# A change to a kernel

A Trainium2 kernel in raw Bass. Each change is traced through the code before it is run; then its result is given, and at the end why.

## The inputs

From the reference program:

~~~python
kernel_name = 'mk_decoder_preln_d1_seqx_r2_07b9dd'
~~~

The reference program's inputs, by name, type and shape:

~~~text
x: float32 [2, 2048, 512]
ctx_1024: float32 [2, 154, 512]
L0_attn_w_qkv: float32 [512, 1536]
L0_attn_proj_matrix: float32 [16, 32, 128]
L0_attn_w_out: float32 [512, 512]
L0_attn_b_out: float32 [512]
L0_xattn_Wq: float32 [512, 512]
L0_xattn_bq: float32 [512]
L0_xattn_Wk: float32 [512, 512]
L0_xattn_bk: float32 [512]
L0_xattn_Wv: float32 [512, 512]
L0_xattn_bv: float32 [512]
L0_xattn_Wo: float32 [512, 512]
L0_xattn_bo: float32 [512]
L0_ffn_router_w: float32 [512, 8]
L0_ffn_w_gate: float32 [8, 512, 256]
L0_ffn_w_up: float32 [8, 512, 256]
L0_ffn_w_down: float32 [8, 256, 512]
L0_ffn_ws_gate: float32 [512, 512]
L0_ffn_ws_up: float32 [512, 512]
L0_ffn_ws_down: float32 [512, 512]
~~~

## The kernel

This version passes the check below. Parts that the changes do not touch are left out, as marked.

~~~python
import itertools
from contextlib import ExitStack
import concourse.bass as bass
import numpy as np
from concourse import mybir
F32 = mybir.dt.float32
F32R = mybir.dt.float32r
BF16 = mybir.dt.bfloat16
ALU = mybir.AluOpType
ACT = mybir.ActivationFunctionType
AX = mybir.AxisListType
P = 128
# ... lines 13 to 18 left out
HG = P // HD
G = H // HG
# ... lines 21 to 27 left out
E = 8
TOP = 6
FE = 256
UNITS = E + 2
FT = FE // P
UNIT = 2 * C * FE + FT * D
MULS = 7
# ... lines 35 to 71 left out
def decoder_kernel(nc, a, out):
# ... lines 73 to 82 left out
    w_dram = nc.dram_tensor("w_scratch", [UNITS, FT, P, 7, 2, 2 * P], F32).ap()
    with ExitStack() as whole:
# ... lines 85 to 93 left out
        with ExitStack() as places:
# ... lines 95 to 99 left out
            first.wg = place("wg", [P, FT, MULS, 2, 2 * P], F32R)
# ... lines 101 to 136 left out
def project(nc, a, NBLK, BLK, x_blk, q_dram, ident, f_w, k3, q_in, q_out, kv_w, ks_w, w_kv, first_heads, half,
# ... lines 138 to 197 left out
    with ExitStack() as ctx:
# ... lines 199 to 240 left out
        with nc.Block() as block:
# ... lines 242 to 326 left out
            def _(act):
# ... lines 328 to 330 left out
                def take(key):
# ... lines 332 to 336 left out
                    elif kind == "V":
# ... lines 338 to 340 left out
                    else:
# ... lines 342 to 345 left out
                        elif kind == "K":
# ... lines 347 to 355 left out
                def feature(key):
# ... lines 357 to 360 left out
                    elif key == ("F", 0):
# ... lines 362 to 392 left out
            def _(dve):
# ... lines 394 to 458 left out
                def take_all(keys):
                    for key in keys:
                        if key[1] == "KV":
                            kv_out(key[0])
                        elif key[1] == "KS":
                            ks_out(key[0])
                        elif key[1] != "V":
# ... lines 466 to 513 left out
            def _(pe):
                def bank_free(key):
# ... lines 516 to 518 left out
                    elif n >= 0:
                        pe.wait_ge(dve_read, DVE_AT[JOBS[n]])
                def piece(key, lo, hi):
# ... lines 522 to 526 left out
                    for n in range(lo, hi):
# ... lines 528 to 530 left out
                        elif kind == "KV":
                            mm = nc.tensor.transpose(out[:, n * P:(n + 1) * P], kv_sum[:, n * P:(n + 1) * P], ident[:])
                        elif kind == "KS":
# ... lines 534 to 549 left out
                def ready(key):
# ... lines 551 to 553 left out
                    elif kind == "KV":
                        pe.wait_ge(kv_taken, m + 1)
                    elif kind != "KS":
# ... lines 557 to 625 left out
def attend_linear(nc, a, NBLK, BLK, x_blk, q_dram, x1_dram, xq_dram, ident, f_w, q3, q_in, q_out, xq_out, kv_w, ks_w, qp,
# ... lines 627 to 650 left out
    with ExitStack() as ctx:
# ... lines 652 to 700 left out
        with nc.Block() as block:
# ... lines 702 to 774 left out
            def _(act):
# ... lines 776 to 797 left out
                def turned(i, t):
                    if t == 0 and i:
                        act.wait_ge(xq_full, G * i)
                    elif t == 0:
# ... lines 802 to 1045 left out
def attend_cross(nc, a, NB, BLK, x1_dram, xq_dram, x2_dram, x3_dram, xq_out, x2_out, x3_out, ident, half, stage, first):
# ... lines 1047 to 1078 left out
    with ExitStack() as ctx:
# ... lines 1080 to 1124 left out
        norm_hi, norm_lo, mx_in = sem("norm_hi"), sem("norm_lo"), sem("mx_in")
# ... lines 1126 to 1128 left out
        K_COLS = 2 * G * KW
        rough = (num[:].rearrange("p g t -> p (g t)"), stage[:, 2 * C * D:3 * C * D])
        k_nat = [t[:, 0:K_COLS].bitcast(F32R).rearrange("p (s g k) -> p s g k", s=2, g=G) for t in rough]
        v_tmp = [t[:, K_COLS:K_COLS + D] for t in rough]
        spread_raw = xn[:, 0].rearrange("p (g n) -> p g n", g=G)
        K_DMAS = 3 * HG
        def key_rows(b, r, j):
            return k_w[r * HD:(r + 1) * HD, b, j].rearrange("p g k -> p (g k)").bitcast(F32)
        def key_source(b, s, j):
            return k_nat[b][j * HD:(j + 1) * HD, s].rearrange("p g k -> p (g k)").bitcast(F32)
        def context_of(b):
            return ctx_t if b else first.ctx
        def bank_of(*key):
            return bank[POS[key] % BANKS]
        def slot_of(i, g):
            return (G * i + g) % QRING
        def first_sources():
            return [a_rows(stage, 0, 0, 0), a_rows(stage, 0, 0, 1)] + [first.sums[:, k] for k in range(4)] + \
                [a_rows(stage, 0, 1, 1)]
        with nc.Block() as block:
            @block.sync
            def _(sp):
                def load_context(b):
                    sp.dma_start(ctx_t[:], a["ctxT"][b].rearrange("(c p) n -> p c n", p=P)).then_inc(ctx_in, 16)
                def load_q(i, g):
                    n = G * i + g
                    if n >= QRING:
                        sp.wait_ge(s_full, SU * (n - QRING + 1))
                    if i == NBLK - 1 and g == 0:
                        for landed in xq_out:
                            sp.wait_ge(landed, 32 * NBLK)
                    src = xq_dram[i].rearrange("s (j d) (g t) -> s d g j t", j=HG, g=G)
                    for r, s in enumerate((HI, LO, HI)):
                        sp.dma_start(q3[r * HD:(r + 1) * HD, n % QRING].bitcast(F32), src[s, :, g]).then_inc(q_in[n % QRING], 16)
                def place_keys(b, js):
                    sp.wait_ge(dve_read, DVE_AT[(b, "CK", G - 1)])
                    if b:
                        sp.wait_ge(k_row, NB)
                    for r, s in enumerate((HI, HI, LO)):
                        for j in js:
                            sp.dma_start(key_rows(b, r, j), key_source(b, s, j)).then_inc(k_in, 16)
                def stores(i):
                    sp.wait_ge(dve_read, DVE_AT[(i, "O", TT - 1)])
                    sp.dma_start(x2_dram[i], x[:].rearrange("p t d -> p (t d)")).then_inc(x2_out, 16)
                    sp.wait_ge(act_read, ACT_AT[(i, "T", TT - 1)])
                    sp.dma_start(x3_dram[i], x3[:].rearrange("p g t -> p (g t)")).then_inc(x3_out, 16)
                def load_x(i):
                    if i:
                        sp.wait_ge(x2_out, 16 * i)
                        sp.wait_ge(xn_set, TT * i)
                    sp.dma_start(x[:].rearrange("p t d -> p (t d)"), x1_dram[i]).then_inc(x_in, 16)
# ... lines 1180 to 1192 stand in the diff
                for i in range(NBLK):
                    for n in (4 * i + 6, 4 * i + 7, 4 * i + 8, 4 * i + 9):
                        if n < G * NBLK:
                            load_q(n // G, n % G)
                    if i % BLK == 0 and i + BLK < NBLK:
                        load_context(i // BLK + 1)
                    if FETCH(i):
                        place_keys(i // BLK + 1, range(HG))
                    if i == NBLK - 2:
                        sp.wait_ge(dve_read, DVE_AT[(NB - 1, "CV", 1)])
                        sp.wait_ge(k_in, 16 * K_DMAS * NB)
                        for part in range(FT):
                            sp.dma_start(unit_slot(stage, part).rearrange("p (c n) -> p c n", n=P),
                                         unit_part(a["units"], 0, part)).then_inc(next_in, 16)
                        sp.dma_start(unit_slot(stage, FT), unit_part(a["units"], 0, FT)).then_inc(next_in, 16)
                        sp.wait_ge(v_set, 2 * NB)
                        sp.wait_ge(x3_out, 16 * 2)
                        for n in range(X3_SLOTS):
                            sp.dma_start(x3_slot(stage, n), x3_part(x3_dram, n)).then_inc(next_in, 16)
                    if i == NBLK - 1:
                        sp.wait_ge(s_full, SU * G * NBLK)
                        sp.dma_start(first.x_last[:], x3_part(x3_dram, X3_SLOTS)).then_inc(first.sems["x_in"], 16)
                        sp.dma_start(first.r_raw[:], a["router"].rearrange("(c p) n -> p c n", p=P))\
                            .then_inc(first.sems["const_in"], 16)
                    if i:
                        stores(i - 1)
                        load_x(i)
                stores(NBLK - 1)
            @block.gpsimd
            def _(pool):
                nc.gpsimd.memset(mxp[:], 0.0).then_inc(zero_set, 1)
                pool.wait_ge(zero_set, 1)
                for b in range(NB):
                    if b:
                        pool.wait_ge(filled, POS[(0, "CV", 1)] + 1)
                        pool.wait_ge(k_row, b)
                    nc.gpsimd.memset(k_w[K3:ROWS, b].bitcast(F32), -1.0).then_inc(k_row, 1)
                pool.wait_ge(k_row, NB)
                pool.wait_ge(late_in, 64)
                nc.gpsimd.tensor_copy(spread[:], spread_raw).then_inc(spread_set, 1)
                def reciprocal_low(i, n):
                    cols = slice(n * TB // 2, (n + 1) * TB // 2)
                    pool.wait_ge(rec_hi, 2 * i + n + 1)
                    nc.gpsimd.tensor_tensor(rec[:, LO, cols], den[:, 1, cols], rec[:, HI, cols].bitcast(F32),
                                            ALU.subtract).then_inc(rec_set, 1)
                def add_bias(i, t):
                    if t == 0:
                        pool.wait_ge(x_in, 16 * (i + 1))
                    nc.gpsimd.tensor_tensor(x[:, t], x[:, t], bias[:], ALU.add).then_inc(xb_set, 1)
                def normalised_low(i):
                    for g in range(G):
# ... lines 1244 to 1261 left out
                def first_low(js):
                    sources = first_sources()
                    for j in js:
# ... lines 1265 to 1295 left out
            def _(act):
# ... lines 1297 to 1325 left out
                def turned(i, tiles=range(TT)):
                    for t in tiles:
                        if t == 0 and i:
                            act.wait_ge(x3_out, 16 * i)
                        elif t == 0:
# ... lines 1331 to 1335 left out
                def maxima_out(i):
                    act.wait_ge(filled, POS[(i, "MT")] + 1)
                    if i:
                        act.wait_ge(mx_in, 16 * G * i)
                    nc.scalar.copy(mxt[:], bank_of(i, "MT")[0:H, :]).then_inc(act_read, 1)
                    act.wait_ge(act_read, ACT_AT[(i, "MT")])
                    for g in range(G):
                        act.dma_start(q3[K3:ROWS, slot_of(i, g)].bitcast(F32).rearrange("p j t -> p (j t)"),
                                      mxt[g * HG:(g + 1) * HG].bitcast(F32)).then_inc(mx_in, 16)
# ... lines 1345 to 1526 left out
            def _(pe):
                def bank_free(*key):
# ... lines 1529 to 1531 left out
                    elif n >= 0:
# ... lines 1533 to 1569 left out
                def score(i, g, j):
                    n = SU * (G * i + g)
                    if g == 0 and j == 0:
                        if i % BLK == 0:
                            pe.wait_ge(k_row, i // BLK + 1)
                        pe.wait_ge(mx_in, 16 * G * (i + 1))
# ... lines 1576 to 1740 left out
def experts(nc, a, NB, BLK, x2_dram, x3_dram, w_dram, x2_out, x3_out, out_bat, ident,
            stage, first):
    HALVES = NB * BLK // 2
    STEPS = HALVES * UNITS
# ... lines 1745 to 1749 left out
    ROUTER = {UNITS * h - 3: h for h in range(1, HALVES)}
    FIRST = lambda n: n < STEPS and n % UNITS == 0
# ... lines 1752 to 1760 left out
    def done(n, f, j):
        return 2 * MULS * n + MULS * f + j + 1
    with ExitStack() as ctx:
# ... lines 1764 to 1769 left out
        sb("place_wg", [P, FT * MULS * 2 * 2 * P])
# ... lines 1771 to 1776 left out
        xb = sb("xb", [P, MULS, 2, 2 * TB], F32R)
# ... lines 1778 to 1791 left out
        share = sb("share", [P, HALVES * NT, UNITS])
# ... lines 1793 to 1801 left out
        x_hi, x_lo = sem("x_hi"), sem("x_lo")
# ... lines 1803 to 1820 left out
        with nc.Block() as block:
            @block.sync
            def _(sp):
                def load_part(n, part, landed):
                    sp.dma_start(unit_slot(stage, part).rearrange("p (c n) -> p c n", n=P) if part < FT
                                 else unit_slot(stage, part), unit_part(a["units"], n % UNITS, part)).then_inc(landed, 16)
                def keep_weights(n, f):
                    sp.wait_ge(w_lo, done(n, f, MULS - 1))
                    sp.wait_ge(w_out, 16 * (FT * n + f))
                    sp.dma_start(w_dram[n, f], wg[:, f].bitcast(F32)).then_inc(w_out, 16)
                def fetch_weights(n, f, p):
                    e, (lo, hi) = n % UNITS, PARTS[p]
# ... lines 1833 to 1835 left out
                def load_tokens(half):
                    sp.wait_ge(x_lo, MULS * half)
# ... lines 1838 to 1845 left out
                def store(half, k):
                    sp.wait_ge(d_taken, POS[("D", UNITS * (half + 1) - 1, (1 - k) * TT + TT - 1)] + 1)
                    first = (2 * half + k) % BLK * TT
                    sp.dma_start(out_bat[2 * half // BLK][:, first:first + TT], acc[:, k * TT:(k + 1) * TT])\
                        .then_inc(out_done, 16)
                sp.dma_start(pick[:], a["pick"]).then_inc(late_in, 16)
                sp.dma_start(lower[:], a["lower"]).then_inc(late_in, 16)
                sp.wait_ge(x2_out, 16 * NB * BLK)
                sp.wait_ge(x3_out, 16 * NB * BLK)
                load_acc(0, 1)
                load_acc(0, 0)
                for n in range(STEPS):
                    half = n // UNITS
                    if n + 1 < STEPS:
                        kept = n + 1 >= UNITS
                        if n < UNITS:
                            keep_weights(n, 0)
                        if kept:
                            fetch_weights(n + 1, 0, 0)
                            fetch_weights(n + 1, 0, 1)
                        else:
                            load_part(n + 1, 0, w_in[0])
                        if FIRST(n) and n:
                            store(half - 1, 1)
                            load_acc(half, 1)
                        if n < UNITS:
                            keep_weights(n, 1)
                        if not kept:
                            load_part(n + 1, 1, w_in[1])
                        sp.wait_ge(wd_lo, FT * (n + 1))
                        load_part(n + 1, FT, d_in)
                        if kept:
                            fetch_weights(n + 1, 1, 0)
                            fetch_weights(n + 1, 1, 1)
                        if FIRST(n) and n:
                            store(half - 1, 0)
                            load_acc(half, 0)
                    if n % UNITS == 3 and half + 1 < HALVES:
                        load_tokens(half + 1)
                store(HALVES - 1, 1)
                store(HALVES - 1, 0)
                sp.wait_ge(out_done, 16 * 2 * HALVES)
            @block.gpsimd
            def _(pool):
                def weight_sums(n, f):
                    a11, a12, a21, a22 = [a_rows(stage, f, row, half) for row in range(2) for half in range(2)]
                    s1, s2, s4, s3 = [sums[:, k] for k in range(4)]
                    at = 4 * (FT * n + f)
                    if n:
                        pool.wait_ge(w_in[f], 16 * n)
                    pool.wait_ge(w_lo, done(n, f, -1))
                    nc.gpsimd.tensor_tensor(s1, a21, a22, ALU.add).then_inc(sum_set, 1)
                    pool.wait_ge(sum_set, at + 1)
                    nc.gpsimd.tensor_tensor(s2, s1, a11, ALU.subtract).then_inc(sum_set, 1)
                    pool.wait_ge(sum_set, at + 2)
# ... lines 1901 to 1910 stand in the diff
                def down_low(n):
                    for f in range(FT):
                        cols = slice(f * D, (f + 1) * D)
                        pool.wait_ge(wd_hi, FT * n + f + 1)
                        nc.gpsimd.tensor_tensor(wd[:, n % 2, LO, cols], d_raw[:, cols], wd[:, n % 2, HI, cols].bitcast(F32),
                                                ALU.subtract).then_inc(wd_lo, 1)
                def product(n, f):
                    pool.wait_ge(silu_set, active(n, f, 1))
                    pool.wait_ge(up1, FT * n + f + 1)
                    if n:
                        pool.wait_ge(ht_lo, 4 * (n - 1) + HT_ORDER[(f, 1)] + 1)
                    nc.gpsimd.tensor_tensor(h[:, f, 1], g[:, f, 1], up[:], ALU.mult).then_inc(h1_set, 1)
# ... lines 1923 to 1930 stand in the diff
                    product(n, 0)
                    if n + 1 < UNITS:
                        weight_sums(n + 1, 0)
                        weights_low(n + 1, 0)
                    product(n, 1)
            @block.scalar
            def _(act):
                def weight_high(n, f, j):
                    if j in (2, 3, 4, 5):
                        act.wait_ge(sum_set, 4 * (FT * n + f) + j - 1)
                    elif n:
                        act.wait_ge(w_in[f], 16 * n)
                    if n:
                        act.wait_ge(mul, done(n - 1, f, j))
                        act.wait_ge(w_out, 16 * (FT * (n - 1) + f + 1))
                    source = sums[:, j - 2] if j in (2, 3, 4, 5) else a_rows(stage, f, j // 6, (0, 1, 0, 0, 0, 0, 1)[j])
                    nc.scalar.copy(wg[:, f, j, HI], source).then_inc(w_hi, 1)
                def down_high(n):
                    if n:
                        act.wait_ge(d_in, 16 * n)
                    if n >= 2:
                        act.wait_ge(d_full, POS[("D", n - 2, TILES - 1)] + 1)
                    for f in range(FT):
                        cols = slice(f * D, (f + 1) * D)
                        nc.scalar.copy(wd[:, n % 2, HI, cols], d_raw[:, cols]).then_inc(wd_hi, 1)
                def tokens_high(half, j):
                    if half:
                        act.wait_ge(mul, done(UNITS * half - 1, 1, j))
                    if half == 0 and j in (0, 1):
                        pass
                    elif j in (2, 3, 5, 6):
                        act.wait_ge(t_set, 4 * half + {2: 1, 3: 2, 5: 3, 6: 4}[j])
                    else:
                        act.wait_ge(x_in, 16 + 64 * half)
                    nc.scalar.copy(xb[:, j, HI], tokens[j]).then_inc(x_hi, 1)
                def take(n, f, j, dst, read):
                    act.wait_ge(mul, done(n, f, j))
                    if n or f:
                        act.wait_ge(read, FT * n + f)
                    nc.scalar.copy(dst[:], pg[f][BANK[j]][:]).then_inc(m_set, 1)
                def silu(n, f, k):
                    act.wait_ge((gate0, gate1)[k], FT * n + f + 1)
                    nc.scalar.activation(g[:, f, k], g[:, f, k], ACT.Silu).then_inc(silu_set, 1)
                def hidden_high(n, f, k):
                    act.wait_ge((h0_set, h1_set)[k], FT * n + f + 1)
                    if n:
                        act.wait_ge(d_full, POS[("D", n - 1, (2 - k) * TT - 1)] + 1)
                    nc.scalar.copy(ht[:, HI, f, k], h[:, f, k]).then_inc(ht_hi, 1)
                def router(half):
                    act.wait_ge(own, OWN * half + 2)
                    nc.scalar.activation(ex[:], ex[:], ACT.Exp).then_inc(exp_set, 1)
                def phase(n, f):
                    live, last = n < STEPS, n % UNITS == UNITS - 1 and n + 1 < STEPS
                    following = (n, 1) if f == 0 else (n + 1, 0)
                    fetch = following[0] < UNITS
                    half = (n + 1) // UNITS
                    if f == 0 and n:
                        hidden_high(n - 1, 1, 1)
                        if FIRST(n):
                            tokens_high(half, MULS - 1)
                    for j in range(2 if fetch else 0):
                        weight_high(*following, j)
                    if live:
                        take(n, f, 0, m0, gate0)
                    if last and f:
                        tokens_high(half, 0)
                    if fetch:
                        weight_high(*following, 2)
                    if f == 0 and n:
                        hidden_high(n - 1, 0, 0)
                    if f and live:
                        hidden_high(n, 0, 1)
                    if live:
                        silu(n, f, 0)
                    if last and f:
                        tokens_high(half, 1)
                    if live:
                        take(n, f, 2, m2, up1)
                    if last and f:
                        tokens_high(half, 2)
                    if f == 0 and n:
                        hidden_high(n - 1, 1, 0)
                    for j in range(3, 5 if fetch else 0):
                        weight_high(*following, j)
                    if live:
                        take(n, f, 3, m03, gate1)
                    if last and f:
                        tokens_high(half, 3)
                    for j in range(5, MULS if fetch else 0):
# ... lines 2020 to 2026 stand in the diff
                    if last and f:
                        tokens_high(half, 4)
                    if live:
                        silu(n, f, 1)
                    if last and f:
                        tokens_high(half, 5)
                for j in range(MULS):
                    tokens_high(0, j)
                for n in range(STEPS + 1):
                    phase(n, 0)
                    phase(n, 1)
            @block.vector
            def _(dve):
                def take_logits(half, k):
                    if half:
                        dve.wait_ge(d_full, POS[("LT", half - 1, 0)] + 1)
                    dve.wait_ge(d_full, POS[("LG", half, k)] + 1)
                    nc.vector.tensor_copy(lg[:, k], bank_of("LG", half, k)[:]).then_inc(d_taken, 1)
                def chain(n, ins):
                    ins.then_inc(own, 1)
                    dve.wait_ge(own, n)
                per_e = lt[:].rearrange("p n (e o) -> p n e o", o=1).broadcast_to([P, NT, E, E])
                per_f = lt[:].rearrange("p n (o e) -> p n o e", o=1).broadcast_to([P, NT, E, E])
                low = lower[:].rearrange("p (o n) -> p o n", o=1).broadcast_to([P, NT, E * E])
                gt_flat = gt[:].rearrange("p n e f -> p n (e f)")
                per_n = lambda t: t[:].rearrange("p (n o) -> p n o", o=1).broadcast_to([P, NT, E])
                def router_top(half):
                    n = OWN * half
                    dve.wait_ge(d_full, POS[("LT", half, 0)] + 1)
                    nc.vector.tensor_copy(lt[:].rearrange("p n e -> p (n e)"), bank_of("LT", half, 0)[:, 0:NT * E])\
                        .then_inc(d_taken, 1)
                    dve.wait_ge(d_taken, POS[("LT", half, 0)] + 1)
                    chain(n + 1, nc.vector.tensor_reduce(top[:], lt[:], AX.X, ALU.max))
                    chain(n + 2, nc.vector.tensor_tensor(ex[:], lt[:], per_n(top), ALU.subtract))
                def router_rank(half):
                    n = OWN * half
                    if half == 0:
                        dve.wait_ge(late_in, 32)
                    chain(n + 3, nc.vector.tensor_tensor(gt[:], per_f, per_e, ALU.is_gt))
                    chain(n + 4, nc.vector.tensor_reduce(rank[:], gt[:], AX.X, ALU.add))
                    chain(n + 5, nc.vector.tensor_tensor(gt[:], per_f, per_e, ALU.is_equal))
                def router_ties(half):
                    n = OWN * half
                    chain(n + 6, nc.vector.tensor_tensor(gt_flat, gt_flat, low, ALU.mult))
                    chain(n + 7, nc.vector.tensor_reduce(rank2[:], gt[:], AX.X, ALU.add))
                    chain(n + 8, nc.vector.tensor_tensor(rank[:], rank[:], rank2[:], ALU.add))
                    chain(n + 9, nc.vector.tensor_scalar(rank[:], rank[:], TOP - 0.5, None, ALU.is_lt))
                def router_share(half):
                    n = OWN * half
                    dve.wait_ge(exp_set, half + 1)
                    chain(n + 10, nc.vector.tensor_reduce(top[:], ex[:], AX.X, ALU.add))
# ... lines 2078 to 2082 left out
                def token_sum(half, k):
                    if k == (0 if half else 1):
                        dve.wait_ge(x_in, 16 + 64 * half)
                    if k == 2:
                        dve.wait_ge(d_full, POS[("LG", half, 1)] + 1)
                    if k in (1, 3):
                        dve.wait_ge(t_set, 4 * half + (1, 2)[k // 2])
                    if k == 3:
                        dve.wait_ge(x_lo, MULS * half + 2)
                    dst, left, right = ((t_a[:], b12, b11), (t_b[:], b22, t_a[:]), (b12, b22, b12), (b21, b21, t_b[:]))[k]
                    nc.vector.tensor_tensor(dst, left, right, ALU.subtract).then_inc(t_set, 1)
                def tokens_low(half, j):
                    dve.wait_ge(x_hi, MULS * half + j + 1)
                    nc.vector.tensor_tensor(xb[:, j, LO], tokens[j], xb[:, j, HI].bitcast(F32), ALU.subtract)\
                        .then_inc(x_lo, 1)
                def first_gate(n, f):
                    dve.wait_ge(mul, done(n, f, 1))
                    dve.wait_ge(m_set, copied(n, f, 0))
                    nc.vector.tensor_tensor(g[:, f, 0], pg[f][2][:], m0[:], ALU.add).then_inc(gate0, 1)
                def second_gate(n, f):
                    if n:
                        dve.wait_ge(h1_set, FT * (n - 1) + f + 1)
                    dve.wait_ge(mul, done(n, f, 4))
                    dve.wait_ge(m_set, copied(n, f, 3))
                    nc.vector.tensor_tensor(g[:, f, 1], pg[f][1][:], m03[:], ALU.add).then_inc(gate1, 1)
                def second_up(n, f):
                    if n or f:
                        dve.wait_ge(h1_set, FT * n + f)
                    dve.wait_ge(mul, done(n, f, 5))
                    dve.wait_ge(m_set, copied(n, f, 2))
                    nc.vector.tensor_tensor(up[:], pg[f][0][:], m2[:], ALU.add).then_inc(up1, 1)
                def product(n, f):
                    dve.wait_ge(mul, done(n, f, 6))
                    dve.wait_ge(silu_set, active(n, f, 0))
                    nc.vector.tensor_tensor(h[:, f, 0], g[:, f, 0], pg[f][0][:], ALU.mult).then_inc(h0_set, 1)
                def hidden_low(n, f, k):
                    dve.wait_ge(ht_hi, 4 * n + HT_ORDER[(f, k)] + 1)
                    nc.vector.tensor_tensor(ht[:, LO, f, k], h[:, f, k], ht[:, HI, f, k].bitcast(F32), ALU.subtract)\
                        .then_inc(ht_lo, 1)
                def add_down(n, i):
                    half, e, at = n // UNITS, n % UNITS, (i + TT) % TILES
                    if e == 0 and i % TT == 0:
                        dve.wait_ge(acc_in[at // TT], 16 * (half + 1))
                    dve.wait_ge(d_full, POS[("D", n, i)] + 1)
                    nc.vector.scalar_tensor_tensor(acc[:, at], bank_of("D", n, i)[:], share[:, NT * half + at, e:e + 1],
                                                   acc[:, at], ALU.mult, ALU.add).then_inc(d_taken, 1)
                def first_phase(n):
                    live, later = n < STEPS, n - 1 in ROUTER
                    half = n // UNITS
                    if n:
                        product(n - 1, 1)
                        hidden_low(n - 1, 1, 1)
                    if FIRST(n) and n:
# ... lines 2136 to 2144 stand in the diff
                            tokens_low(half, 5)
                        hidden_low(n - 1, 0, 0)
                        if later:
                            router_ties(ROUTER[n - 1])
                        add_down(n - 1, 1)
                    if live:
                        second_gate(n, 0)
                    if n:
                        if FIRST(n):
# ... lines 2154 to 2163 stand in the diff
                            router_share(ROUTER[n - 1])
                    if n in ROUTER:
                        take_logits(ROUTER[n], 0)
                        take_logits(ROUTER[n], 1)
                def second_phase(n):
                    live, later = n < STEPS, n - 1 in ROUTER
                    last = n % UNITS == UNITS - 1 and n + 1 < STEPS
                    half = (n + 1) // UNITS
                    if live:
                        product(n, 0)
                        first_gate(n, 1)
                        hidden_low(n, 0, 1)
                    if last:
                        tokens_low(half, 0)
                    if n:
                        add_down(n - 1, 4)
                        if last:
                            tokens_low(half, 1)
                        if later:
                            token_sum(ROUTER[n - 1], 0)
                        add_down(n - 1, 5)
                        if last:
                            tokens_low(half, 2)
                        if later:
                            token_sum(ROUTER[n - 1], 1)
                    if live:
                        second_gate(n, 1)
                    if n:
                        add_down(n - 1, 6)
                        if last:
# ... lines 2194 to 2199 stand in the diff
                        router_share(0)
                    if n:
                        add_down(n - 1, 7)
                        if last:
                            tokens_low(half, 4)
# ... lines 2205 to 2219 stand in the diff
            @block.tensor
            def _(pe):
                def bank_free(*key):
                    if POS[key] >= 2:
                        pe.wait_ge(d_taken, POS[key] - 1)
                def logits(half, k):
                    if half or k:
                        pe.wait_ge(x_in, 16 + 64 * half)
                    if half == 0:
                        pe.wait_ge(const_in, 16)
                    bank_free("LG", half, k)
                    for c in range(C):
                        source = ((b11, b21), (b12, b22))[k][c // 2]
                        mm = nc.tensor.matmul(bank_of("LG", half, k)[c * HD:(c + 1) * HD, :], r_raw[:, c, 0:HD],
                                              source[:, c % 2 * TB:(c % 2 + 1) * TB], start=True, stop=True,
                                              skip_group_check=True)
                    mm.then_inc(d_full, 1)
                def turn_logits(half):
                    bank_free("LT", half, 0)
                    pe.wait_ge(d_taken, POS[("LG", half, 1)] + 1)
                    if half == 0:
                        pe.wait_ge(late_in, 32)
                    for n in range(NT):
                        mm = nc.tensor.matmul(bank_of("LT", half, 0)[:, n * E:(n + 1) * E],
                                              lg[:, n // TT, n % TT * P:(n % TT + 1) * P], pick[:], start=True, stop=True,
                                              skip_group_check=True)
                    mm.then_inc(d_full, 1)
                def product(n, f, j):
                    if FIRST(n) and f == 0:
                        pe.wait_ge(x_lo, MULS * (n // UNITS) + j + 1)
                    if n == 0:
                        pe.wait_ge(w_lo, done(n, f, j))
                    elif n < UNITS and j == 0:
                        pe.wait_ge(w_lo, done(n, f, MULS - 1))
                    elif n >= UNITS and j == 0:
                        pe.wait_ge(w_back[f], 32 * (n - UNITS + 1))
                    if n and j in FRESH:
                        pe.wait_ge((h0_set, gate0, gate1)[j], FT * (n - 1) + f + 1)
                    if j in (3, 4, 5, 6):
                        pe.wait_ge(*{3: (m_set, copied(n, f, 0)), 4: (m_set, copied(n, f, 2)), 5: (m_set, copied(n, f, 3)),
                                      6: (up1, FT * n + f + 1)}[j])
                    k = 0
                    for c in range(2):
                        for s, m in PASSES:
                            mm = nc.tensor.matmul(pg[f][BANK[j]][:], wg[:, f, j, s, c * P:(c + 1) * P],
                                                  xb[:, j, m, c * TB:(c + 1) * TB], start=(k == 0 and j in FRESH),
                                                  stop=(k == 5), skip_group_check=True)
                            k += 1
                    mm.then_inc(mul, 1)
                def down(n, i):
                    k, t = 1 - i // TT, i % TT
                    if i == 0:
                        pe.wait_ge(wd_lo, FT * (n + 1))
                    if t == 0:
                        pe.wait_ge(ht_lo, 4 * n + 4 - 2 * k)
                    bank_free("D", n, i)
                    at = 0
                    for f in range(FT):
                        for s, m in PASSES:
                            mm = nc.tensor.matmul(bank_of("D", n, i)[:], ht[:, s, f, k, t * P:(t + 1) * P],
                                                  wd[:, n % 2, m, f * D:(f + 1) * D], start=(at == 0),
                                                  stop=(at == 3 * FT - 1))
                            at += 1
                    mm.then_inc(d_full, 1)
                logits(0, 0)
                logits(0, 1)
                for n in range(STEPS + 1):
                    for f in range(FT):
                        for j in range(MULS):
                            if n < STEPS:
# ... lines 2290 to 2296 stand in the diff
                            logits(ROUTER[n], 1)
                        if n in ROUTER and f:
                            turn_logits(ROUTER[n])
def kernel(**inputs):
    import concourse.bacc as bacc
    from concourse.bass_utils import run_bass_kernel_spmd
    f = {k.removeprefix("L0_"): np.asarray(v) for k, v in inputs.items()}
    proj = f["attn_proj_matrix"]
    features = np.zeros((P, G, HG, F), np.float32)
    for h in range(H):
        g, j = h // HG, h % HG
        features[j * HD:(j + 1) * HD, g, j] = proj[h]
    ctx = f["ctx_1024"].transpose(0, 2, 1)
    rest = np.concatenate([ctx[:, :, P:], np.repeat(ctx[:, :, -1:], KPAD - KREM, 2)], 2)
    ctx_t = np.concatenate([ctx[:, :, :P], rest, rest, rest, rest, rest], 2)
    def chunks(w):
        return w.reshape(-1, P, w.shape[1]).transpose(1, 0, 2).reshape(P, -1)
    gates = list(f["ffn_w_gate"]) + np.split(f["ffn_ws_gate"], 2, axis=1)
    ups = list(f["ffn_w_up"]) + np.split(f["ffn_ws_up"], 2, axis=1)
    downs = list(f["ffn_w_down"]) + np.split(f["ffn_ws_down"], 2, axis=0)
    units = [np.concatenate([chunks(g), chunks(u), chunks(d)], 1) for g, u, d in zip(gates, ups, downs)]
    router = np.zeros((D, P), np.float32)
    router[:, :E] = f["ffn_router_w"]
    arrays = {
        "x": f["x"], "w_qkv": f["attn_w_qkv"], "features": features.reshape(P, -1),
        "features3": np.concatenate([proj.transpose(1, 0, 2).reshape(HD, -1)] * 3, 0), "w_out": f["attn_w_out"],
        "b_out": f["attn_b_out"].reshape(1, D), "ctxT": ctx_t,
        "WqT": f["xattn_Wq"].T, "WkT": f["xattn_Wk"].T, "WvT": f["xattn_Wv"].T, "WoT": f["xattn_Wo"].T,
        "bqT": f["xattn_bq"].reshape(C, P).T, "bkT": f["xattn_bk"].reshape(C, P).T,
        "bv": f["xattn_bv"].reshape(1, D), "bo": f["xattn_bo"].reshape(1, D),
        "router": router, "units": np.stack(units + units[:1]),
    }
    arrays.update(constants())
    arrays = {"in_" + k: np.ascontiguousarray(v) for k, v in arrays.items()}
    nc = bacc.Bacc("TRN2", target_bir_lowering=False, num_devices=1)
    aps = {k[3:]: nc.dram_tensor(k, v.shape, mybir.dt.from_np(v.dtype), kind="ExternalInput").ap()
           for k, v in arrays.items()}
    out = nc.dram_tensor("out", f["x"].shape, F32, kind="ExternalOutput").ap()
    decoder_kernel(nc, aps, out)
    got = run_bass_kernel_spmd(nc, [arrays], core_ids=[0])
    return got.results[0]["out"]
~~~

## The check

Each version is built for the chip and then run in the instruction-level simulator with its race detector on. The run must end, and the outputs must be finite and agree with the reference within bounds. A version can fail by a data race, a semaphore race, a deadlock, NaN or inf, wrong values, a read of memory that it has not written, or a refusal by the build. The simulator fills memory that was never written with NaN and refuses most reads of bytes that still belong to an earlier tile.

## Change 1, to the kernel above

~~~diff
--- before.py
+++ after.py
@@ -1180,13 +1180,14 @@
                 sp.dma_start(small[:], a["small"]).then_inc(const_in, 16)
                 sp.dma_start(bv[:], a["bv"].broadcast_to([P, D])).then_inc(const_in, 16)
                 load_q(0, 0)
+                place_keys(0, range(HG // 2))
                 load_q(0, 1)
-                place_keys(0, range(HG // 2))
                 load_q(0, 2)
                 load_q(0, 3)
                 for dst, src in ((one_col[:], "one_col"), (rem_ones[:], "rem_ones"), (spread_raw, "spread")):
                     sp.dma_start(dst.rearrange("p g n -> p (g n)"), a[src]).then_inc(late_in, 16)
                 sp.dma_start(bias[:], a["bo"].broadcast_to([P, D])).then_inc(late_in, 16)
+                sp.wait_ge(mx_in, 16 * G)
                 load_q(1, 0)
                 load_q(1, 1)
                 load_x(0)
@@ -1901,10 +1902,10 @@
                     nc.gpsimd.tensor_tensor(s4, a12, s2, ALU.subtract).then_inc(sum_set, 1)
                     nc.gpsimd.tensor_tensor(s3, a11, a21, ALU.subtract).then_inc(sum_set, 1)
                     pool.wait_ge(sum_set, at + 4)
-                def weights_low(n, f):
+                def weights_low(n, f, js=range(MULS)):
                     sources = (a_rows(stage, f, 0, 0), a_rows(stage, f, 0, 1), sums[:, 0], sums[:, 1], sums[:, 2], sums[:, 3],
                                a_rows(stage, f, 1, 1))
-                    for j in range(MULS):
+                    for j in js:
                         pool.wait_ge(w_hi, done(n, f, j))
                         nc.gpsimd.tensor_tensor(wg[:, f, j, LO], sources[j], wg[:, f, j, HI].bitcast(F32), ALU.subtract)\
                             .then_inc(w_lo, 1)
@@ -1923,8 +1924,10 @@
                 nc.gpsimd.memset(share[:], 1.0).then_inc(share_set, 1)
                 for n in range(STEPS):
                     if n == 0:
-                        pool.wait_ge(x_lo, 5)
-                    if n < UNITS:
+                        weights_low(n, 1, range(2))
+                        weight_sums(n, 1)
+                        weights_low(n, 1, range(2, MULS))
+                    elif n < UNITS:
                         weight_sums(n, 1)
                         weights_low(n, 1)
                     down_low(n)
@@ -2020,7 +2023,7 @@
                         weight_high(*following, j)
                     if f == 0 and live:
                         down_high(n)
-                    if n == 0 and f == 0:
+                    if n == 0 and f:
                         router(0)
                     if n - 1 in ROUTER and f == 0:
                         router(ROUTER[n - 1])
@@ -2136,9 +2139,6 @@
                         token_sum(half, 3)
                     if live:
                         first_gate(n, 0)
-                    if n == 0:
-                        router_top(0)
-                        router_rank(0)
                     if n:
                         add_down(n - 1, 0)
                         if FIRST(n):
@@ -2154,10 +2154,11 @@
                             tokens_low(half, 6)
                         hidden_low(n - 1, 1, 0)
                         add_down(n - 1, 2)
-                    if n == 0:
-                        router_ties(0)
                     if live:
                         second_up(n, 0)
+                    if n == 0:
+                        router_top(0)
+                        router_rank(0)
                     if n:
                         add_down(n - 1, 3)
                         if later:
@@ -2194,6 +2195,8 @@
                             tokens_low(half, 3)
                         if later:
                             token_sum(ROUTER[n - 1], 2)
+                    if n == 0:
+                        router_ties(0)
                     if live:
                         second_up(n, 1)
                     if n == 0:
@@ -2205,15 +2208,14 @@
                     if n in ROUTER:
                         router_top(ROUTER[n])
                         router_rank(ROUTER[n])
-                for j in range(4):
+                tokens_low(0, 0)
+                tokens_low(0, 1)
+                token_sum(0, 2)
+                token_sum(0, 3)
+                for j in range(2, MULS):
                     tokens_low(0, j)
                 take_logits(0, 0)
                 take_logits(0, 1)
-                tokens_low(0, 4)
-                token_sum(0, 2)
-                tokens_low(0, 5)
-                token_sum(0, 3)
-                tokens_low(0, 6)
                 for n in range(STEPS + 1):
                     first_phase(n)
                     second_phase(n)
@@ -2290,7 +2292,7 @@
                                 product(n, f, j)
                             if n and 2 <= j < 6:
                                 down(n - 1, TT * f + j - 2)
-                            if n == 0 and f == 0 and j == 2:
+                            if n == 0 and f == 0 and j == MULS - 1:
                                 turn_logits(0)
                         if n in ROUTER and f == 0:
                             logits(ROUTER[n], 0)
~~~

### Trace

1. The hunks in diff order:
   - `sync` queue of `attend_cross`: `place_keys(0, range(HG // 2))` moves ahead of `load_q(0, 1)`, and `sp.wait_ge(mx_in, 16 * G)` is added before `load_q(1, 0)`.
   - `weights_low` gains `js`, touching `w_hi`, `w_lo`, `wg`.
   - Pool at n=0: `pool.wait_ge(x_lo, 5)` goes, and lows 0 and 1 of f=1 precede `weight_sums(0, 1)`.
   - ACT: `router(0)` moves from `phase(0, 0)` to `phase(0, 1)`.
   - DVE: `router_top(0)` and `router_rank(0)` go after `second_up(0, 0)`, and `router_ties(0)` goes after `second_gate(0, 1)`.
   - DVE prelude: `token_sum(0, 2)` and `token_sum(0, 3)` follow lows 0 and 1, and the logits copies come last.
   - PE: `turn_logits(0)` moves from j=2 to j=6 of f=0.

2. Key placement. Can the wait on `DVE_AT[(0, "CK", G - 1)]` need `load_q(0, 1)`, now behind it? Features 2 and 3 of block 0 already sat behind this wait. Only a CK job, or work queued ahead of one, needing feature 1 of q would close a cycle. The source `k_nat` comes from key projections and the destination is `k_w`, while q3 is disjoint. The `q_in` semaphores are per slot, and `k_in` keeps its total. The DVE job list is left out, and no printed line makes CK read q.

3. The added `mx_in` wait. G DMAs per `maxima_out`, 16 each, reach 16*G after block 0.
   - Could a later call's increments meet it instead? `maxima_out(1)` starts with `act.wait_ge(mx_in, 16 * G * i)`, so its increments come only after the full first count.
   - What lies behind the wait on SP is `load_q(1, 0)`, `load_q(1, 1)`, `load_x(0)`, the loop and `stores(NBLK - 1)`. All four features of block 0, the keys' SP share and four `late_in` DMAs lie before it.
   - Does "MT" of block 0 need x? Printed users of x are `add_bias`, which waits `x_in`, and `stores`. Pool's opening needs only `late_in` 64, already issued.
   - PE's `score(0, 0, 0)` waits the same `mx_in` value. If QRING is 4, `load_q(1, 0)` waits on `s_full` of that score anyway.
   - The engines' main order is left out, so a use of x ahead of "MT" cannot be excluded there, but nothing printed shows one.

4. Pool at n=0. `done(0, 1, j)` is 7+j+1, so the two lows wait `w_hi` 8 and 9.
   - ACT issues `weight_high(0, 1, 0)` and `(0, 1, 1)` first in `phase(0, 0)`, before any `take`; j=0 and 1 wait on no sum. Their sources, `a_rows(stage, f, 0, 0)` and `(0, 1)`, match Pool's.
   - ACT then reaches `weight_high(0, 1, 2)`, waiting `sum_set` 5. Pool's `weight_sums(0, 1)` starts after `w_lo >= 7`, and `at` is 4, so that value arrives. No cycle.
   - Overwriting `sums` is safe: `w_lo >= 7` means every f=0 low has finished, each behind its `w_hi`.
   - PE's n=0 waits 8 to 14 match low order 0 to 6, and `keep_weights(0, 1)` waits 14.

5. Did `x_lo >= 5` guard memory? Pool now passes `w_hi` 9 first. ACT produces that only after all seven `tokens_high(0, j)`, which include the `t_set` 3 and 4 waits. What the old wait adds is DVE lows 2 to 4, which read `t_a`, `t_b`, `b22` and write `xb`. At n=0 Pool writes only `sums`, the lows of `wg` and `wd`, and `h`. Later halves keep token buffers live beside `sums`, so they are separate. The stage bytes of part 1 are read by ACT at n=0 without a printed wait, so their arrival is settled in left-out lines, not by `x_lo`.

6. DVE prelude. `token_sum(0, 3)` waits `x_lo >= 2`: lows 0 and 1 now precede it directly, giving exactly 2. It also waits `t_set >= 2`.
   - By the Winograd pairing, token 1 is old `b21` and token 6 its new value. `x_lo` 2 closes the overwrite against low 1, whose own wait `x_hi` 2 closes ACT's read.
   - `token_sum(0, 2)` overwrites `b12` while lows 2 to 4 are still to come. Those use `t_a`, `t_b` and `b22`. The logits' read of `b12`, and of `b21`, is closed by `d_full` of LG(0, 1); `b22`'s arrival comes through PE's `x_in` wait.
   - A remaining question is whether an earlier `t_a = b12 - b11` still reads `b12`. Low 2, which implied `t_set >= 1`, no longer comes first. No printed call makes sums 0 and 1 for half 0, so they come from an earlier part, left out. The Trainium skill's DVE page says the next op does not start until the pipe empties, while warning that a same-engine read after write needs a semaphore; the hazard here is a write after a read. If DVE made them, a wait or an explicit drain on DVE between the two would order it, and that would be in the left-out lines.
   - ACT's highs 5 and 6 get `t_set` 3 and 4 earlier than before. No cycle.

7. PE and DVE around the router. Must `turn_logits(0)` wait on something behind `router_top(0)`? PE's j=6 needs `up1 >= 1`, from `second_up(0, 0)`, which precedes `router_top(0)`. Then `turn_logits(0)` waits `d_taken` of LG(0, 1), done in the prelude, and `router_top` receives `d_full`. PSUM stays alternate: POS is LG 0, 1, LT 2, then D, with `d_taken` in that order; the first `down` comes at n=1.

8. ACT `router(0)` waits `own` 2. It now follows `take(0, 1, 3)` and `weight_high(1, 0, 6)`. Those need PE f=1 j=3, Pool's `weight_sums(1, 0)` and Pool's `product(0, 0)`. DVE has finished `router_top` before `second_phase(0)`. DVE's `router_share(0)` waits `exp_set` 1, and ACT raises it before `silu(0, 1, 1)`. DVE's `second_up(0, 1)`, ahead of share, needs `mul` 13, available from takes issued before `router(0)`. `own` counts stay in order 1-2, 3-5, 6-9, 10 on, and `share` is complete before `add_down(0, 0)` at n=1.

9. The riskiest access is the early overwrite of `b12` and `b21`, closed against the logits by `d_full` of LG(0, 1) and, for `b21`, against low 1 by `x_lo >= 2`. The riskiest wait is `mx_in`, whose producers lie ahead of it as far as printed lines show. No certain fault was found, so the forecast is a pass, with leftover risk in the unprinted order of `attend_cross`.

Verdict before the run: it passes the check (chance of passing: 80 in 100).

### Result

The version passed the check.

## Why change 1 passed

A near version deadlocked:

~~~text
DeadlockException: Deadlock detected!
simulate(): machine quiescent with 23 timeline(s) still parked — deadlock:
  core 0 I-14698: parked on SemWait { wait: SyncWait { sync_type: semaphore, id: 111, ant_name: Some("first_w_lo"), wait_mode: sem_ge_imm, wait_value: Some(21), wait_reg: None }, receive_overhead_ns: 0 }
  core 0 I-15277: parked on SemWait { wait: SyncWait { sync_type: semaphore, id: 245, ant_name: Some("ex_silu_set"), wait_mode: sem_ge_imm, wait_value: Some(2), wait_reg: None }, receive_overhead_ns: 8 }
[cut]
~~~

From that version to this one:

~~~diff
--- before.py
+++ after.py
@@ -2024,5 +2024,5 @@
                     if f == 0 and live:
                         down_high(n)
-                    if n == 0 and f == 0:
+                    if n == 0 and f:
                         router(0)
                     if n - 1 in ROUTER and f == 0:
@@ -2140,7 +2140,4 @@
                     if live:
                         first_gate(n, 0)
-                    if n == 0:
-                        router_top(0)
-                        router_rank(0)
                     if n:
                         add_down(n - 1, 0)
@@ -2158,8 +2155,9 @@
                         hidden_low(n - 1, 1, 0)
                         add_down(n - 1, 2)
-                    if n == 0:
-                        router_ties(0)
                     if live:
                         second_up(n, 0)
+                    if n == 0:
+                        router_top(0)
+                        router_rank(0)
                     if n:
                         add_down(n - 1, 3)
@@ -2198,4 +2196,6 @@
                         if later:
                             token_sum(ROUTER[n - 1], 2)
+                    if n == 0:
+                        router_ties(0)
                     if live:
                         second_up(n, 1)
~~~

The easiest place to break was the loop PE, DVE and back. PE now issues `turn_logits(0)` only after `product(0, 0, 6)`, whose wait is `up1` >= `FT * n + f + 1` = 1. That increment comes from `second_up(0, 0)`. `router_top(0)` opens with `dve.wait_ge(d_full, POS[("LT", half, 0)] + 1)`, which only `turn_logits(0)` can meet. The passing version puts `router_top(0)` directly after `second_up(0, 0)`, so `up1` is raised first and the wait clears. Each queue runs in program order; the rule, no wait ahead of the work its producer needs, follows from the code.

The near version keeps `router_top(0)` after `first_gate(0, 0)`, ahead of `second_up(0, 0)`. DVE waits for LT, and PE waits for `up1`.

The message prints two parked waits, not the pair itself. They fit as consequences. ACT's `router(0)`, still in `phase(0, 0)`, waits `own` 2 from `router_top` and holds back `silu(0, 0, 1)`. Pool's `product(0, 0)` therefore likely parks on `silu_set` 2. `weights_low(1, 0)` lies behind it, so `w_lo` never reaches `done(1, 0, 6)` = 21, the value `keep_weights(1, 0)` awaits. Moving `router(0)` alone would leave the DVE and PE cycle (not run).

On a chip. No chip run of this version is shown, and a pass in the simulator leaves that open.

The trace in hindsight. The forecast was right. Step 7 decided it: j=6 needs `up1` 1 from `second_up(0, 0)`, which now precedes `router_top(0)`; step 8 closed the ACT side, since DVE has finished `router_top` before `second_phase(0)`. Step 3 misstates two printed details. Pool's opening does not need only `late_in` 64: for b above 0 it also waits `filled` at `POS[(0, "CV", 1)] + 1`. `maxima_out(1)` opens with a `filled` wait, and its `mx_in` wait comes second, though still before its DMAs. The pass shows that neither slip hides a cycle. Step 7's bank order rests on `POS`, whose construction is left out. Step 6's token meanings and step 5's separation of `sums` from the token buffers were partly inferred from left-out lines. Step 6 also gives the drain without the Trainium skill's qualification, on its VectorE page, that an instruction that is not held starts earlier. The simulator result settles steps 2 and 3, that the moved keys and the `mx_in` wait close no cycle there, and that no race was reported on the token buffers.

To carry over. When a PE step is moved later in a product sequence, list the DVE results that the products now ahead of it need, and check that DVE's wait for the moved step comes after it has produced them.
